# A change to a kernel

A Trainium2 kernel in Tile for eight cores. Each change is traced through the code before it is run; then its result is given, and at the end why.

## The inputs

From the reference program:

~~~python
kernel_name = 'mk_metaformer_d1_conv_nchw256_r2_adef15'
~~~

The reference program's inputs, by name, type and shape, before any split over the cores:

~~~text
x: bfloat16 [16, 128, 32, 32]
L0_conv_W_qkv: bfloat16 [384, 128]
L0_conv_W_out: bfloat16 [128, 128]
L0_conv_b_out: bfloat16 [128]
L0_conv_g_norm: bfloat16 [128]
L0_conv_g_out: bfloat16 [128]
L0_ffn_gate_w: bfloat16 [128, 8]
L0_ffn_gate_b: bfloat16 [8]
L0_ffn_W1: bfloat16 [8, 128, 256]
L0_ffn_b1: bfloat16 [8, 256]
L0_ffn_W2: bfloat16 [8, 256, 128]
L0_ffn_b2: bfloat16 [8, 128]
~~~

## The kernel

This version passes the check below. Parts that the changes do not touch are left out, as marked.

~~~python
import random
import numpy as np
from concourse import mybir, bass
from concourse.libnrt import PhysicalAddress, get_dma_mask_from_physical, logical_to_physical_core_id
F32 = mybir.dt.float32
F16 = mybir.dt.float16
I32 = mybir.dt.int32
BF = mybir.dt.bfloat16
AF = mybir.ActivationFunctionType
OP = mybir.AluOpType
AX = mybir.AxisListType
POOL = mybir.EngineType.Pool
SP = mybir.EngineType.SP
N = 1024
NT = 8
E = 8
SCALE = 32 ** -0.5
CORES = [list(range(8))]
WARM = 31.0
SPLIT = 0
X2 = [0, 1]
UPER = 5.0
WIDE, IMG0, PER = [(0, 0, 0), (0, 2, 2)], 4.0, 20.0
CHUNKS = [(0, 0, 512), (0, 512, 512), (1, 0, 256), (1, 256, 256), (1, 512, 256), (1, 768, 256)]
SINGLE = [(b,) for b in range(8)]
UP = [(0, 1), (2, 3), (4, 5)]
ACC = [(6,), (7,)]
def input_shard_spec():
    return {"x": (("core_a", "core_b", "hbm"), None, None, None)}
class Plan:
    LAT = 0.2
    def __init__(self, sources, starts, cold_until, warm_until, keep_warm):
        self.ops, self.sources, self.transfers = [], sources, []
        self.starts, self.cold_until = starts, cold_until
        self.warm_until, self.keep_warm = warm_until, keep_warm
    def op(self, eng, dur, fn, reads=(), writes=(), alloc=(), bonus=0.0, banks=SINGLE):
        durs = dur if isinstance(dur, dict) else {eng: dur}
        self.ops.append(dict(durs=durs, fn=fn, reads=list(reads), writes=list(writes), alloc=list(alloc), bonus=bonus, banks=banks))
    def link(self):
        ops = self.ops
        last_w, readers = {}, {}
        for i, o in enumerate(ops):
            o["deps"], o["succ"] = set(), set()
            for r in o["reads"]:
                if r in last_w:
                    o["deps"].add(last_w[r])
                else:
                    assert r in self.sources, r
            for w in o["writes"]:
                if w in last_w:
                    o["deps"].add(last_w[w])
                o["deps"].update(readers.get(w, ()))
            for r in o["reads"]:
                readers.setdefault(r, set()).add(i)
            for w in o["writes"]:
                last_w[w], readers[w] = i, set()
            o["deps"].discard(i)
            o["from"] = max([self.sources.get(r, 0.0) for r in o["reads"]], default=0.0)
        self.users = {}
        for i, o in enumerate(ops):
            for d in o["deps"]:
                ops[d]["succ"].add(i)
            for k in o["reads"] + o["writes"]:
                self.users.setdefault(k, set()).add(i)
        for o in reversed(ops):
            o["prio"] = min(o["durs"].values()) + max([ops[s]["prio"] + self.LAT for s in o["succ"]], default=0.0)
# ... lines 67 to 119 left out
    def cost(self, end):
        received = stored = 0.0
        for i, r, s in self.transfers:
            received = max(end[i][0], received) + r
            stored = max(received + 1.0, stored) + s
        return stored
# ... lines 126 to 150 left out
def kernel(tc, ins, outs):
# ... lines 152 to 155 left out
    HALF = N // 2
    halves = [slice(0, HALF), slice(HALF, N)]
    chunks = CHUNKS
    with (
# ... lines 160 to 162 left out
        tc.tile_pool(name="dr", bufs=1, space=bass.MemoryType.DRAM) as dr,
    ):
        recv = [cst.tile([128, 7, w], BF, name=f"recv{i}") for i, (_, _, w) in enumerate(chunks)]
        with tc.collective(replica_groups=CORES, shared_outs=[r[:] for r in recv], sems=len(chunks)) as cc:
            xs = [cst.tile([128, N], BF, name=f"x{b}") for b in range(nb)]
            xv = [x_in[b].rearrange("c h w -> c (h w)") for b in range(nb)]
            cen, eye, neg, head = (cst.tile([128, 128], F16, name=k) for k in ("cen", "eye", "neg", "head"))
            hcol = cst.tile([128, 4], F16, name="hcol")
            wq = cst.tile([128, 3, 128], BF, name="wq")
            wo = cst.tile([128, 128], BF, name="wo")
            gnorm = cst.tile([128, 1], BF, name="gnorm")
            bout = cst.tile([128, 1], BF, name="bout")
            gout = cst.tile([128, 1], BF, name="gout")
            gate = cst.tile([128, E], BF, name="gate")
            gate_last = cst.tile([128, E], BF, name="gate_last")
            gatep = cst.tile([128, E], F16, name="gatep")
            b2 = cst.tile([128, 128], BF, name="b2")
            w1 = cst.tile([128, E, 256], BF, name="w1")
            w1_last = cst.tile([128, E, 256], BF, name="w1_last")
            w1p = cst.tile([128, E, 256], F16, name="w1p")
            expo = cst.tile([128, 1], F32, name="expo")
            w2 = cst.tile([128, 2 * E, 128], BF, name="w2")
# ... lines 185 to 198 left out
            nc.sync.dma_start(out=gate_last[:], in_=ins["L0_ffn_gate_w"][127, :].partition_broadcast(128))
            nc.sync.dma_start(out=w1[:], in_=ins["L0_ffn_W1"].rearrange("e c h -> c e h"))
            nc.sync.dma_start(out=w1_last[:], in_=ins["L0_ffn_W1"][:, 127, :].partition_broadcast(128))
            gz = cst.tile([128, 1], F32, name="gz")
            last = slice(96, 128)
            one_one = float(np.array([1.0, 1.0], np.float16).view(np.float32)[0])
            nc.gpsimd.memset(b2[:], 0.0)
            nc.sync.dma_start(out=b2[0:E, :], in_=ins["L0_ffn_b2"][:, :])
            nc.sync.dma_start(out=w2[:], in_=ins["L0_ffn_W2"].rearrange("e (j p) c -> p (e j) c", j=2))
            nc.gpsimd.memset(expo[:], -0.5)
            nc.gpsimd.dma_start(out=gatep[127:128, :], in_=ins["L0_ffn_gate_b"][:].unsqueeze(0))
            nc.gpsimd.dma_start(out=w1p[127:128, :, :], in_=ins["L0_ffn_b1"][:, :].unsqueeze(0))
            ones = cst.tile([128, 128], F16, name="ones")
            nc.vector.memset(ones[:], 1.0)
            x2s = [cst.tile([128, N], F16, name=f"x2{b}") for b in range(nb)]
            xns = [cst.tile([128, N], F16, name=f"xn{b}") for b in range(nb)]
            cwbs = [cst.tile([128, E, N], F16, name=f"cwb{b}") for b in range(nb)]
            cw8s = [cst.tile([128, N], F16, name=f"cw8{b}") for b in range(nb)]
            for t in xns:
                nc.vector.memset(t[last, :].bitcast(F32), one_one)
            nc.vector.tensor_scalar(cen[:], eye[:], -1.0 / 128, None, op0=OP.add)
            nc.vector.tensor_scalar(neg[:], eye[:], -1.0, None, op0=OP.mult)
            nc.vector.memset(head[:], 0.0)
            nc.vector.memset(hcol[:], 0.0)
# ... lines 223 to 228 left out
            biases = cst.tile([128, 6], F32, name="biases")
            for i in range(3):
                nc.vector.memset(biases[:, i:i + 1], lnbias[i])
                nc.vector.memset(biases[:, 3 + i:4 + i], expbias[i])
            cen, eye, neg, head, hcol, one1 = cen[:], eye[:], neg[:], head[:], hcol[:], ones[:, 0:1]
            wT = cst.tile([128, 3, 128], F16, name="wT")
            woT = cst.tile([128, 128], F16, name="woT")
            sp_id = nc.sync.partition_id()
            gf = cst.tile([128, 1], F32, name="gf")
            nc.vector.tensor_copy(gf[:], gnorm[:])
            for t in cw8s:
                nc.vector.memset(t[:], 0.0)
            boutf = cst.tile([128, 1], F32, name="boutf")
            bout32 = cst.tile([128, 1], F32, name="bout32")
            wide = WIDE
            N_HS = 22
            rbufs = [[wk.tile([128, HALF], F32, name=f"r{h}_{b}") if 1 in wide[b] else None for h in range(2)] for b in range(nb)]
            wg = cst.tile([128, 3, 128], F16, name="wg")
            zs = [None] * nb
            def mm_ns(*cols):
                return sum(max(0.027, c * 0.000514) for c in cols)
            def weights(plan):
                def project(T):
                    for j in range(3):
                        nc.tensor.matmul(T["wps"][:, 128 * j:128 * j + 128], wq[:, j, :], eye, start=True, stop=True)
                plan.op("PE", mm_ns(128, 128, 128), project, ["wq", "K"], ["wps"], ["wps"])
                plan.op(None, {"ACT": 0.464, "DVE": 0.47}, {"ACT": lambda T: nc.scalar.activation(
                    wg[:].rearrange("p j c -> p (j c)"), T["wps"][:, 0:384], AF.Copy, scale=gf[:]), "DVE": lambda T: nc.vector.tensor_scalar(
                    wg[:].rearrange("p j c -> p (j c)"), T["wps"][:, 0:384], gf[:], None, op0=OP.mult)}, ["wps", "gf"], ["wg"], (), 30.0)
                plan.op("PE", mm_ns(384), lambda T: nc.tensor.matmul(
                    T["wcs"][:, 0:384], cen, wg[:].rearrange("p j c -> p (j c)"), start=True, stop=True), ["wg", "K"], ["wcs"], ["wcs"])
                plan.op(None, {"ACT": 0.371, "DVE": 0.47}, {"ACT": lambda T: nc.scalar.copy(wT[:].rearrange("p j c -> p (j c)"), T["wcs"][:, 0:384]),
                    "DVE": lambda T: nc.vector.tensor_copy(wT[:].rearrange("p j c -> p (j c)"), T["wcs"][:, 0:384])}, ["wcs"], ["wT"], (), 30.0)
                plan.op("PE", mm_ns(128), lambda T: nc.tensor.matmul(T["wos"][:, 0:128], wo[:], eye, start=True, stop=True), ["wo", "K"], ["wos"], ["wos"])
                plan.op(None, {"ACT": 0.158, "DVE": 0.2}, {"ACT": lambda T: nc.scalar.copy(woT[:], T["wos"][:, 0:128]), "DVE": lambda T: nc.vector.tensor_copy(woT[:], T["wos"][:, 0:128])}, ["wos"], ["woT"])
                for e in range(0, E, 2):
                    plan.op("POOL", 1.105, lambda T, e=e: nc.gpsimd.tensor_tensor(
                        w1p[0:127, e:e + 2, :], w1[0:127, e:e + 2, :], w1_last[0:127, e:e + 2, :], op=OP.subtract), ["w1"], [f"w1p{e}"])
                def biases_out(T):
                    nc.gpsimd.tensor_copy(boutf[:], bout[:])
                    nc.gpsimd.tensor_scalar(gz[:], gout[:], 32 * 128 ** 0.5, None, op0=OP.mult)
                    nc.gpsimd.tensor_tensor(bout32[:], boutf[:], gz[:], op=OP.mult)
                plan.op("POOL", 0.6, biases_out, ["bout"], ["boutf"])
                plan.op("POOL", 0.2, lambda T: nc.gpsimd.tensor_tensor(gatep[0:127, :], gate[0:127, :], gate_last[0:127, :], op=OP.subtract), ["gate"], ["gatep"])
            def conv(b, plan, bonus):
                xt = xs[b]
                n_ = lambda s: f"{s}{b}"
                def op(eng, dur, fn, reads, writes, alloc=()):
                    fix = lambda l: [k if k in plan.sources or k in ("wT", "woT", "wg", "table", "gatep", "boutf") else n_(k) for k in l]
                    bind = lambda f: lambda T: f(lambda k: T[n_(k)])
                    fn = {e: bind(f) for e, f in fn.items()} if isinstance(fn, dict) else bind(fn)
                    plan.op(eng, dur, fn, fix(reads), fix(writes), fix(alloc), bonus)
                def evac(dst, src, reads, writes, w=512, bias=None, scale=1.0):
                    dur = {"ACT": 0.051 + w * 0.000833 + (0.093 if bias is not None else 0.0), "DVE": 0.07 + w * (0.00104 if bias is None else 0.00127)}
                    if bias is None:
                        act, dve = lambda P: nc.scalar.copy(dst, src(P)), lambda P: nc.vector.tensor_copy(dst, src(P))
                    else:
                        act = lambda P: nc.scalar.activation(dst, src(P), AF.Identity, bias=bias[1], scale=scale)
                        dve = lambda P: nc.vector.tensor_scalar(dst, src(P), bias[0], scale, op0=OP.add, op1=OP.mult)
                    op(None, dur, {"ACT": act, "DVE": dve}, reads, writes)
                def sb(name, shape, dt):
                    return wk.tile(shape, dt, name=f"{name}_{b}")
                def both(name, dt, w=HALF):
                    return [sb(f"{name}{h}", [128, w], dt) for h in range(2)]
                tok = lambda src, t: src[t // 4][:, (t % 4) * 128:(t % 4 + 1) * 128]
                def inverse_wide(sq_t, key, kind, h):
                    n = f"{kind}{h}"
                    r = rbufs[b][h]
                    op("PE", mm_ns(512), lambda P: nc.tensor.matmul(P(f"S{n}")[:], ones[:], sq_t[:], start=True, stop=True), [key], [f"S{n}"], [f"S{n}"])
                    op("ACT", 0.571, lambda P: nc.scalar.activation(r[:], P(f"S{n}")[:], AF.Ln, scale=lnscale[kind], bias=biases[:, kind:kind + 1]), [f"S{n}"], [f"r{n}"])
                    op("ACT", 0.614 if kind == 0 else 0.520, lambda P: nc.scalar.activation(
                        r[:], r[:], AF.Exp, scale=-0.5, bias=biases[:, 3:4] if kind == 0 else 0.0), [], [f"r{n}", f"rp{kind}{h}"])
                    return r
                sq = both("sq", BF)
                for h in range(2):
                    op("PE", mm_ns(512), lambda P, h=h: nc.tensor.matmul(P(f"xc{h}")[:], cen, xt[:, halves[h]], start=True, stop=True),
                       ["K", f"xin{b}{h}"], [f"xc{h}"], [f"xc{h}"])
                    op("ACT", 0.478, lambda P, h=h: nc.scalar.activation(sq[h][:], P(f"xc{h}")[:], AF.Square), [f"xc{h}"], [f"sq{h}"])
                def spread(rows, key, h, ps, heads=False):
                    def go(P):
                        for t in range(4):
                            lhs = rows[:, 128 * t:128 * t + 128] if heads else rows[:, t:t + 1].to_broadcast([128, 128])
                            nc.tensor.matmul(P(ps)[:, t * 128:(t + 1) * 128], lhs, eye, start=True, stop=True)
                    op("PE", mm_ns(*[128] * 4), go, [key, "K"], [ps], [ps])
                def replicate(rows, key, h, name):
                    t = sb(f"{name}{h}", [128, 512], F16)
                    go = lambda v: lambda P: v.tensor_copy(t[:].rearrange("p (a d) -> p a d", d=32), rows[:].unsqueeze(2).to_broadcast([128, 16, 32]))
                    op(None, {"POOL": 0.55, "DVE": 0.34}, {"POOL": go(nc.gpsimd), "DVE": go(nc.vector)}, [key], [f"{name}{h}"])
                    return t
                def inverse(sq_t, key, kind, h, ps_out):
                    n = f"{kind}{h}"
                    ps, var, rp = f"s{n}", sb(f"var{n}", [128, 4], F32), sb(f"rp{n}", [128, 4], F16)
                    def sums(P):
                        for t in range(4):
                            nc.tensor.matmul(P(ps)[:, t:t + 1], sq_t[:, t * 128:(t + 1) * 128], one1, start=True, stop=True)
                    op("PE", mm_ns(*[1] * 4), sums, [key, "K"], [ps], [ps])
                    dst = var if kind == 0 else rp
                    if wide[b][kind] == 2:
                        scale, eps = ((1.0 / 128, 1e-18 / 128), (1024.0, 1024e-12), (1.0 / 128, 1e-5))[kind]
                        op("DVE", 0.073, lambda P: nc.vector.tensor_scalar(var[:], P(ps)[:, 0:4], scale, eps, op0=OP.mult, op1=OP.add), [ps], [f"var{n}"])
                        op("POOL", 0.983, lambda P: nc.gpsimd.tensor_tensor(dst[:], var[:], expo[:].to_broadcast([128, 4]), op=OP.pow), [f"var{n}"], [f"pw{n}"])
                    else:
                        op("ACT", 0.15, lambda P: nc.scalar.activation(var[:], P(ps)[:, 0:4], AF.Ln, scale=lnscale[kind], bias=biases[:, kind:kind + 1]), [ps], [f"var{n}"])
# ... lines 332 to 336 left out
                        op("DVE", 0.073, lambda P: nc.vector.tensor_scalar(rp[:], var[:], 6e4, None, op0=OP.min), [f"pw{n}"], [out])
# ... lines 338 to 342 left out
                        op("DVE", 0.602, lambda P, h=h, r=r: nc.vector.tensor_tensor(xr[h][:], xt[:, halves[h]], r[:], op=OP.mult), [f"r0{h}"], [f"xr{h}"])
                    else:
                        inverse(sq[h], f"sq{h}", 0, h, f"rb{h}")
                        op("DVE", 0.602, lambda P, h=h: nc.vector.tensor_tensor(xr[h][:], xt[:, halves[h]], P(f"rb{h}")[:], op=OP.mult), [f"rb{h}"], [f"xr{h}"])
# ... lines 347 to 350 left out
                    def qt(P, h=h):
                        for t in range(4):
                            nc.tensor.matmul(P(f"qt{h}")[:, t * 128:(t + 1) * 128], tok(xr, 4 * h + t), wT[:, 0, :], start=True, stop=True)
                    op("PE", mm_ns(*[128] * 4), qt, [f"xr{h}", "wT"], [f"qt{h}"], [f"qt{h}"])
                    op("DVE", 0.598, lambda P, h=h: nc.vector.tensor_reduce(
                        qm[h][:], P(f"qt{h}")[:].rearrange("p (a d) -> p a d", d=32), axis=AX.X, op=OP.max), [f"qt{h}"], [f"qm{h}"])
# ... lines 357 to 359 left out
                    op("DVE", 0.598, lambda P, h=h: nc.vector.tensor_reduce(mk2[:, h:h + 1], P(f"kp{h}")[:], axis=AX.X, op=OP.max), [f"kp{h}"], [f"mk2{h}"])
                op("DVE", 0.069, lambda P: nc.vector.tensor_tensor(mk[:], mk2[:, 0:1], mk2[:, 1:2], op=OP.max), ["mk20", "mk21"], ["mk"])
# ... lines 362 to 364 left out
                    def qs(P, h=h):
                        for t in range(4):
                            ts = slice(t * 128, (t + 1) * 128)
                            nc.tensor.matmul(P(f"q{h}")[:, ts], wT[:, 0, :], xr[h][:, ts], start=True, stop=False)
                            nc.tensor.matmul(P(f"q{h}")[:, ts], qmr[h][:, ts], neg, start=False, stop=True)
# ... lines 370 to 372 left out
                for h in range(2):
                    def ks(P, h=h):
                        for t in range(4):
                            o = P(f"kt{h}")[:, t * 128:(t + 1) * 128]
                            nc.tensor.matmul(o, tok(xr, 4 * h + t), wT[:, 1, :], start=True, stop=False)
                            nc.tensor.matmul(o, mk[:].to_broadcast([128, 128]), neg, start=False, stop=True)
                    op("PE", mm_ns(*[128] * 8), ks, [f"xr{h}", "wT", "mk", "K2"], [f"kt{h}"], [f"kt{h}"])
                    def vs(P, h=h):
                        for t in range(4):
                            nc.tensor.matmul(P(f"v{h}")[:, t * 128:(t + 1) * 128], tok(xr, 4 * h + t), wT[:, 2, :], start=True, stop=True)
                    op("PE", mm_ns(*[128] * 4), vs, [f"xr{h}", "wT"], [f"v{h}"], [f"v{h}"])
                    evac(vt[h][:].rearrange("p t c -> p (t c)"), lambda P, h=h: P(f"v{h}")[:], [f"v{h}"], [f"vt{h}"])
                if b and SPLIT:
                    op("ACT", 1.283, lambda P: nc.scalar.preload_act_table_set("natural_log_exp_and_others"), ["q0", "q1", "kt0", "kt1"], ["table"])
                dep = ["table"] if b and SPLIT else []
                for h in range(2):
                    op("ACT", 0.478, lambda P, h=h: nc.scalar.activation(eq[h][:], P(f"q{h}")[:], AF.Exp), [f"q{h}"] + dep, [f"eq{h}"])
                for h in range(2):
                    op("ACT", 0.478, lambda P, h=h: nc.scalar.activation(ek[h][:].rearrange("p t c -> p (t c)"), P(f"kt{h}")[:], AF.Exp), [f"kt{h}"] + dep, [f"ek{h}"])
                if b and SPLIT:
                    op("ACT", 1.283, lambda P: nc.scalar.preload_act_table_set("gelu_and_others"), ["eq0", "eq1", "ek0", "ek1"], ["table"])
                rs = [sb(f"rs{h}", [128, 16], F16) for h in range(2)]
                for h in range(2):
                    def qsum(P, h=h):
                        for t in range(4):
                            nc.tensor.matmul(P(f"sS{h}")[:, 4 * t:4 * t + 4], eq[h][:, t * 128:(t + 1) * 128], hcol, start=True, stop=True)
                    op("PE", mm_ns(*[4] * 4), qsum, [f"eq{h}", "K"], [f"sS{h}"], [f"sS{h}"])
                    def recip(P, h=h):
                        with nc.allow_low_precision(reason="fp16 operand of a matmul"):
                            nc.vector.reciprocal(rs[h][:], P(f"sS{h}")[:, 0:16])
                    op("DVE", 0.17, recip, [f"sS{h}"], [f"rs{h}"])
                qn = eq
                for h in range(2):
                    spread(replicate(rs[h], f"rs{h}", h, "rsr"), f"rsr{h}", h, f"rq{h}", True)
                    op("DVE", 0.602, lambda P, h=h: nc.vector.tensor_tensor(qn[h][:], eq[h][:], P(f"rq{h}")[:], op=OP.mult), [f"rq{h}", f"eq{h}"], [f"qn{h}"])
                def context(P):
                    for t in range(NT):
                        nc.tensor.matmul(P("cp")[:, 0:128], vt[t // 4][:, t % 4, :], ek[t // 4][:, t % 4, :], start=(t == 0), stop=(t == NT - 1))
                    for t in range(NT):
                        nc.tensor.matmul(P("cp")[:, 128:129], ek[t // 4][:, t % 4, :], one1, start=(t == 0), stop=(t == NT - 1))
                op("PE", mm_ns(*[128] * 8, *[1] * 8), context, ["ek0", "ek1", "vt0", "vt1", "K"], ["cp"], ["cp"])
                ctx, rk, g = sb("ctx", [128, 128], F16), sb("rk", [128, 1], F32), sb("g", [128, 128], F16)
                op("DVE", 0.202, lambda P: nc.vector.scalar_tensor_tensor(ctx[:], P("cp")[:, 0:128], SCALE, head, op0=OP.mult, op1=OP.mult), ["cp", "K2"], ["ctx"])
                op("DVE", 0.071, lambda P: nc.vector.reciprocal(rk[:], P("cp")[:, 128:129]), ["cp"], ["rk"])
                op("PE", mm_ns(128), lambda P: nc.tensor.matmul(P("gp")[:, 0:128], ctx[:], woT[:], start=True, stop=True), ["ctx", "woT"], ["gp"], ["gp"])
                op("DVE", 0.258, lambda P: nc.vector.tensor_scalar(g[:], P("gp")[:, 0:128], rk[:], None, op0=OP.mult), ["gp", "rk"], ["g"])
                sy, z = sq, both("z", F16)
                yb = [t[:].rearrange("p t c -> p (t c)") for t in vt]
                zs[b] = z
                for h in range(2):
                    op("PE", mm_ns(512), lambda P, h=h: nc.tensor.matmul(P(f"y{h}")[:], g[:], qn[h][:], start=True, stop=True), ["g", f"qn{h}"], [f"y{h}"], [f"y{h}"])
                    op("ACT", 0.571, lambda P, h=h: nc.scalar.activation(sy[h][:], P(f"y{h}")[:], AF.Square, bias=boutf[:]), [f"y{h}", "boutf"], [f"sy{h}"])
                    if wide[b][1] != 1:
                        evac(yb[h], lambda P, h=h: P(f"y{h}")[:], [f"y{h}", "boutf", f"sy{h}"], [f"yb{h}"], bias=(boutf[:], bout32[:]), scale=gz[:])
                for h in range(2):
                    if wide[b][1] == 1:
                        r = inverse_wide(sy[h], f"sy{h}", 1, h)
                        op("DVE", 0.663, lambda P, h=h, r=r: nc.vector.scalar_tensor_tensor(z[h][:], P(f"y{h}")[:], boutf[:], r[:], op0=OP.add, op1=OP.mult),
                           [f"y{h}", f"r1{h}", "boutf"], [f"z{h}"])
                    else:
                        inverse(sy[h], f"sy{h}", 1, h, f"ry{h}")
                        op("DVE", 0.602, lambda P, h=h: nc.vector.tensor_tensor(z[h][:], yb[h], P(f"ry{h}")[:], op=OP.mult), [f"yb{h}", f"ry{h}"], [f"z{h}"])
                sx, xc2, xn = sq, xr, xns[b]
                for h in range(2):
                    def centre(P, h=h):
                        if X2[b]:
                            nc.tensor.matmul(P(f"xd{h}")[:], cen, x2s[b][:, halves[h]], start=True, stop=True)
                            return
                        nc.tensor.matmul(P(f"xd{h}")[:], cen, xt[:, halves[h]], start=True, stop=False)
                        nc.tensor.matmul(P(f"xd{h}")[:], cen, z[h][:], start=False, stop=True)
                    if X2[b]:
                        add = lambda v: lambda P, h=h: v.tensor_tensor(x2s[b][:, halves[h]], z[h][:], xt[:, halves[h]], op=OP.add)
                        op(None, {"DVE": 0.34, "POOL": 1.1}, {"DVE": add(nc.vector), "POOL": add(nc.gpsimd)}, [f"z{h}"], [f"x2{h}"])
                    op("PE", mm_ns(512) if X2[b] else mm_ns(512, 512), centre, [f"x2{h}" if X2[b] else f"z{h}", "K"], [f"xd{h}"], [f"xd{h}"])
                    op("ACT", 0.478, lambda P, h=h: nc.scalar.activation(sx[h][:], P(f"xd{h}")[:], AF.Square), [f"xd{h}"], [f"sx{h}"])
                    if wide[b][2] != 1:
                        evac(xc2[h][:], lambda P, h=h: P(f"xd{h}")[:], [f"xd{h}", f"sx{h}"], [f"xcs{h}"])
                for h in range(2):
                    if wide[b][2] == 1:
                        r = inverse_wide(sx[h], f"sx{h}", 2, h)
                        op("DVE", 0.602, lambda P, h=h, r=r: nc.vector.tensor_tensor(xn[0:127, halves[h]], P(f"xd{h}")[0:127, :], r[0:127, :], op=OP.mult), [f"xd{h}", f"r2{h}"], [f"xn{h}"])
                    else:
                        inverse(sx[h], f"sx{h}", 2, h, f"rx{h}")
                        op("DVE", 0.602, lambda P, h=h: nc.vector.tensor_tensor(xn[0:127, halves[h]], xc2[h][0:127, :], P(f"rx{h}")[0:127, :], op=OP.mult), [f"xcs{h}", f"rx{h}"], [f"xn{h}"])
                yield
                sh = [128, NT, E]
                m8, d, p, top = (sb(k, sh, F32) for k in ("m8", "d", "p", "top"))
                lg = lambda P: P("lp")[:, 0:64].rearrange("p (t e) -> p t e", e=E)
                s = sb("s", [128, NT], F32)
                cw, cs = sb("cw", [128, E, NT], F16), sb("cs", [64, 128], F16)
                def logits(P):
                    for t in range(NT):
                        nc.tensor.matmul(P("lp")[:, 8 * t:8 * t + 8], xn[:, t * 128:(t + 1) * 128], gatep[:], start=True, stop=True)
                op("PE", mm_ns(*[8] * 8), logits, ["xn0", "xn1", "gatep"], ["lp"], ["lp"])
                m1 = sb("m1", [128, NT], F32)
                op("DVE", 0.135, lambda P: nc.vector.tensor_reduce(m1[:], lg(P), axis=AX.X, op=OP.max), ["lp"], ["m1"])
                op("DVE", 0.135, lambda P: nc.vector.tensor_tensor(d[:], lg(P), m1[:].unsqueeze(2).to_broadcast(sh), op=OP.subtract), ["lp", "m1"], ["d"])
                def maxes(P):
                    for t in range(NT):
                        nc.vector.max(m8[:, t, :], P("lp")[:, 8 * t:8 * t + 8])
                op("DVE", 0.6, maxes, ["lp"], ["m8"])
                th, den = sb("th", sh, F32), sb("den", sh, F32)
                op("ACT", 0.147, lambda P: nc.scalar.activation(th[:], d[:], AF.Tanh, scale=0.5), ["d", "table"], ["th"])
                op("DVE", 0.102, lambda P: nc.vector.tensor_scalar(den[:], th[:], -1.0, 1.0, op0=OP.mult, op1=OP.add), ["th"], ["den"])
                op("DVE", 0.469, lambda P: nc.vector.reciprocal(den[:], den[:]), [], ["den"])
                op("DVE", 0.135, lambda P: nc.vector.scalar_tensor_tensor(p[:], th[:], 1.0, den[:], op0=OP.add, op1=OP.mult), ["th", "den"], ["p"])
                op("DVE", 0.135, lambda P: nc.vector.tensor_tensor(top[:], lg(P), m8[:, :, 1:2].to_broadcast(sh), op=OP.is_ge), ["lp", "m8"], ["top"])
                op("DVE", 0.135, lambda P: nc.vector.tensor_reduce(s[:], p[:], axis=AX.X, op=OP.add), ["p"], ["s"])
                op("DVE", 0.135, lambda P: nc.vector.tensor_tensor(top[:], top[:], p[:], op=OP.mult), ["p"], ["top"])
                op("DVE", 0.119, lambda P: nc.vector.reciprocal(s[:], s[:]), [], ["s"])
                op("DVE", 0.135, lambda P: nc.vector.tensor_tensor(
                    cw[:].rearrange("p e t -> p t e"), top[:], s[:].unsqueeze(2).to_broadcast(sh), op=OP.mult), ["top", "s"], ["cw"])
                op("PE", mm_ns(128), lambda P: nc.tensor.matmul(P("ct")[0:64, 0:128], cw[:].rearrange("p e t -> p (e t)"), eye, start=True, stop=True),
                   ["cw", "K"], ["ct"], ["ct"])
                evac(cs[:], lambda P: P("ct")[0:64, 0:128], ["ct"], ["cs"], 128)
                cd = dr.tile([E, N], F16, name=f"cd{b}")
                op("SP", 2.2, lambda P: nc.sync.dma_start(out=cd[:].rearrange("e (t p) -> (e t) p", t=NT), in_=cs[:]), ["cs"], ["cd"])
                for e in range(E):
                    op("SP", 0.38, lambda P, e=e: nc.sync.dma_start(out=cwbs[b][:, e, :], in_=cd[e, :].partition_broadcast(128)), ["cd"], [f"ie{e}"])
                    op("DMA", 2.3 if e == 0 else 0.8, lambda P: None, [f"ie{e}"], [f"cwe{e}"])
                    if e == 1:
                        op("SP", 0.38, lambda P: nc.sync.dma_start(out=cw8s[b][0:E, :], in_=cd[:]), ["cd"], ["ie8"])
                        op("DMA", 0.05, lambda P: None, ["ie8"], ["cw8"])
            def deliver(i, o):
                b, lo, w = chunks[i]
                for arm in tc.SwitchCoreId([POOL], n=512):
                    rank = arm.logical % 8
                    root = logical_to_physical_core_id(arm.logical - rank, arm.node_id_4, trn_type="TRN2")
                    mask = get_dma_mask_from_physical(arm.pa.phys, root)
                    if rank == 0:
                        base = arm.logical
                        n_in = sum(get_dma_mask_from_physical(logical_to_physical_core_id(base + r, arm.node_id_4, trn_type="TRN2"), root).bit_count() for r in range(1, 8))
                        cc.wait_entry_barrier(synchronizes=[recv[i][:]])
                        cc.wait_inc(cc.sems[i], n_in, acquire=[recv[i][:]])
                        continue
                    to = PhysicalAddress.from_phys(root)
                    cc.remote_dma(recv[i][:, rank - 1, :], o[:], remote_sem=cc.sems[i], pid=to.pnc,
                                  routing_id=arm.pa.rid, dma_engine_mask=mask)
                with tc.If(sp_id == 0):
                    nc.sync.dma_start(out=out_v[b, :, 0:1, lo:lo + w], in_=o[:].unsqueeze(1))
                    nc.sync.dma_start(out=out_v[b, :, 1:8, lo:lo + w], in_=recv[i][:])
            units = [0]
            def moe(plan, i, bonus, ahead):
                b, lo, w = chunks[i]
                xn, cwb = xns[b], cwbs[b]
                n = HALF // w
                half = lo // HALF
                v = slice(lo, lo + w)
                acc = f"acc{i}"
                mm = mm_ns(*[w] * (2 * n))
                def add(eng, dur, fn, reads, writes, alloc=(), banks=SINGLE, first=False):
                    plan.op(eng, dur, fn, reads, writes, alloc, ahead if first else bonus, banks)
                for e0 in range(0, E, n):
                    u = units[0]
                    units[0] += 1
                    hs = hpool.tile([128, 2 * n, w], F16, name="hs", bufs=N_HS)
                    def up(T, e0=e0, u=u):
                        for k in range(2 * n):
                            nc.tensor.matmul(T[f"H{u}"][:, k * w:(k + 1) * w], w1p[:, e0 + k // 2, (k % 2) * 128:(k % 2 + 1) * 128], xn[:, v], start=True, stop=True)
                    def down(T, e0=e0, hs=hs):
                        for k in range(2 * n):
                            nc.tensor.matmul(T[acc][:, 0:w], w2[:, 2 * e0 + k, :], hs[:, k, :], start=(e0 + k == 0), stop=False)
                    add("PE", mm, up, [f"xn{half}{b}"] + [f"w1p{e}" for e in range(e0 // 2 * 2, e0 + n, 2)] + (["table"] if u > 1 or SPLIT else []), [f"H{u}"], [f"H{u}"], UP, True)
                    add("ACT", 0.904, lambda T, u=u, hs=hs: nc.scalar.activation(hs[:].rearrange("p k w -> p (k w)"), T[f"H{u}"][:], AF.Gelu),
                        [f"H{u}", "table"], [f"hs{u % N_HS}"], first=True)
                    def scale(T, e0=e0, hs=hs):
                        h4 = hs[:].rearrange("p (e j) w -> p e j w", j=2)
                        nc.vector.tensor_tensor(h4, h4, cwb[:, e0:e0 + n, v].unsqueeze(2).to_broadcast([128, n, 2, w]), op=OP.mult)
                    add("DVE", 0.602, scale,
                        [f"cwe{e}{b}" for e in range(e0, e0 + n)], [f"hs{u % N_HS}"])
                    add("PE", mm, down, [f"hs{u % N_HS}"] + ([acc] if e0 else []), [acc], [] if e0 else [acc], ACC)
                    yield
                add("PE", mm_ns(w), lambda T: nc.tensor.matmul(T[acc][:, 0:w], b2[:], cw8s[b][:, v], start=False, stop=True), [f"cw8{b}", acc], [acc])
                o = cst.tile([128, w], BF, name=f"o{b}_{lo}")
                add("DVE", 0.07 + w * 0.00104, lambda T: nc.vector.tensor_tensor(o[:], T[acc][:, 0:w], x2s[b][:, v], op=OP.add), [acc, f"x2{half}{b}"], [f"o{i}"])
                plan.transfers.append((len(plan.ops) - 1, 0.5 + w * 0.0049, max(1.46, w * 0.0057)))
                plan.op("POOL", 0.9 + w * 0.0049, lambda T: deliver(i, o), [f"o{i}", f"den{nb - 1}"] + [f"ie{e}{nb - 1}" for e in range(E + 1)] + [f"x2{h}{c}" for h in range(2) for c in range(nb)], [f"sent{i}"] , (), bonus)
            with tc.psum_pool(name="ps", bufs=1) as ps:
                sources = {"K": 1.9, "xin00": 2.5, "xin01": 2.9, "gf": 3.05, "wq": 3.9, "K2": 2.5, "xin10": 4.6, "xin11": 4.6, "wo": 5.3,
                           "w1": 9.2, "bout": 4.8, "gate": 5.6}
                dummy = ps.tile([128, 512], F32, name="dummy", offset=2048 * 7)
                def keep_warm(n, w=128):
                    for _ in range(n):
                        nc.tensor.matmul(dummy[:, 0:w], ones[:], ones[:, 0:1].to_broadcast([128, w]), start=True, stop=True)
                keep_warm(4, 512)
                keep_warm(1, 256)
                plan = Plan(sources, {"DVE": 4.1, "POOL": 4.0}, 5.1, WARM, keep_warm)
                weights(plan)
                gens = [conv(b, plan, IMG0 * (nb - 1 - b)) for b in range(nb)]
                def gelu_table(images):
                    plan.op("ACT", 1.283, lambda T: nc.scalar.preload_act_table_set("gelu_and_others"),
                            [f"{k}{b}" for b in images for k in ["eq0", "eq1", "ek0", "ek1"] + [f"rp{k}{h}" for k in range(3) for h in range(2) if wide[b][k] != 2]] +
                            ["rp001", "rp011"], ["table"])
                def residual(b):
                    for h in range(0 if X2[b] else 2):
                        plan.op("POOL", 1.1, lambda T, b=b, h=h: nc.gpsimd.tensor_tensor(
                            x2s[b][:, halves[h]], zs[b][h][:], xs[b][:, halves[h]], op=OP.add), [f"z{h}{b}"], [f"x2{h}{b}"], (), -5.0)
                ffns = [moe(plan, i, -10.0 - PER * i, -10.0 - UPER * i) for i in range(len(chunks))]
                next(gens[0])
                next(gens[1])
                if SPLIT:
                    gelu_table([0])
                    next(gens[0], None)
                    for _ in range(SPLIT):
                        next(ffns[0])
                next(gens[1])
                if not SPLIT:
                    gelu_table([0, 1])
                    next(gens[0], None)
                next(gens[1], None)
                residual(0)
                residual(1)
# ... lines 585 to 587 left out
                plan.run(lambda name, banks: ps.tile([128, 512 * len(banks)], F32, name=f"p_{name}", offset=2048 * banks[0]), 60)
                sched.__exit__(None, None, None)
~~~

## The check

Each version is built for the chip and then run in the instruction-level simulator with its race detector on. The run must end, and the outputs must be finite and agree with the reference within bounds. A version can fail by a data race, a semaphore race, a deadlock, NaN or inf, wrong values, a read of memory that it has not written, or a refusal by the build. The simulator fills memory that was never written with NaN and refuses most reads of bytes that still belong to an earlier tile. Tile gives a tile its slot at its first write; tiles of one tag take their slots in the order in which the code first writes them, while other ready work may be reordered; a deadlock over slots is found when the kernel is built. The race detector takes semaphore waits and drains, with what follows from them, as order. Queue order serves between TensorE's matmuls and transposes, except in the row-tile case below; on another engine it does not order a compute instruction's write after an earlier compute instruction's read, whatever the distance. It also counts as data races, when nothing orders them, two engines on one PSUM bank and 32-partition quadrant, reads included; two matmuls from different row tiles of one tiling mode into one bank and quadrant; and two Pool instructions in which different Q7 cores both read or both write the same 16 partitions, the cores being counted from each operand's start partition. A wait on an engine's compute instruction covers its earlier compute instructions. Most reads of SBUF or PSUM bytes last written under another tensor's name are refused, padding included.

## Change 1, to the kernel above

~~~diff
--- before.py
+++ after.py
@@ -16,11 +16,15 @@
 E = 8
 SCALE = 32 ** -0.5
 CORES = [list(range(8))]
-WARM = 31.0
+WARM = 27.0
 SPLIT = 0
-X2 = [0, 1]
+X2 = [0, 0]
+W1_AT = 9.2
+RPOOL = 1
+SQP = [(0, 0), (1, 0)]
+SPOOL, SEVERY = 2, 1
 UPER = 5.0
-WIDE, IMG0, PER = [(0, 0, 0), (0, 2, 2)], 4.0, 20.0
+WIDE, IMG0, PER = [(0, 0, 0), (1, 2, 2)], 4.0, 20.0
 CHUNKS = [(0, 0, 512), (0, 512, 512), (1, 0, 256), (1, 256, 256), (1, 512, 256), (1, 768, 256)]
 SINGLE = [(b,) for b in range(8)]
 UP = [(0, 1), (2, 3), (4, 5)]
@@ -239,7 +243,7 @@
             for t in cw8s:
                 nc.vector.memset(t[:], 0.0)
             boutf = cst.tile([128, 1], F32, name="boutf")
-            bout32 = cst.tile([128, 1], F32, name="bout32")
+            ceng = cst.tile([128, 128], F16, name="ceng")
             wide = WIDE
             N_HS = 22
             rbufs = [[wk.tile([128, HALF], F32, name=f"r{h}_{b}") if 1 in wide[b] else None for h in range(2)] for b in range(nb)]
@@ -267,7 +271,7 @@
                 def biases_out(T):
                     nc.gpsimd.tensor_copy(boutf[:], bout[:])
                     nc.gpsimd.tensor_scalar(gz[:], gout[:], 32 * 128 ** 0.5, None, op0=OP.mult)
-                    nc.gpsimd.tensor_tensor(bout32[:], boutf[:], gz[:], op=OP.mult)
+                    nc.gpsimd.tensor_scalar(ceng[:], cen, gz[:], None, op0=OP.mult)
                 plan.op("POOL", 0.6, biases_out, ["bout"], ["boutf"])
                 plan.op("POOL", 0.2, lambda T: nc.gpsimd.tensor_tensor(gatep[0:127, :], gate[0:127, :], gate_last[0:127, :], op=OP.subtract), ["gate"], ["gatep"])
             def conv(b, plan, bonus):
@@ -278,13 +282,13 @@
                     bind = lambda f: lambda T: f(lambda k: T[n_(k)])
                     fn = {e: bind(f) for e, f in fn.items()} if isinstance(fn, dict) else bind(fn)
                     plan.op(eng, dur, fn, fix(reads), fix(writes), fix(alloc), bonus)
-                def evac(dst, src, reads, writes, w=512, bias=None, scale=1.0):
-                    dur = {"ACT": 0.051 + w * 0.000833 + (0.093 if bias is not None else 0.0), "DVE": 0.07 + w * (0.00104 if bias is None else 0.00127)}
+                def evac(dst, src, reads, writes, w=512, bias=None):
+                    dur = {"ACT": 0.051 + w * 0.000833 + (0.093 if bias is not None else 0.0), "DVE": 0.07 + w * 0.00104}
                     if bias is None:
                         act, dve = lambda P: nc.scalar.copy(dst, src(P)), lambda P: nc.vector.tensor_copy(dst, src(P))
                     else:
-                        act = lambda P: nc.scalar.activation(dst, src(P), AF.Identity, bias=bias[1], scale=scale)
-                        dve = lambda P: nc.vector.tensor_scalar(dst, src(P), bias[0], scale, op0=OP.add, op1=OP.mult)
+                        act = lambda P: nc.scalar.activation(dst, src(P), AF.Identity, bias=bias)
+                        dve = lambda P: nc.vector.tensor_scalar(dst, src(P), bias, None, op0=OP.add)
                     op(None, dur, {"ACT": act, "DVE": dve}, reads, writes)
                 def sb(name, shape, dt):
                     return wk.tile(shape, dt, name=f"{name}_{b}")
@@ -421,9 +425,12 @@
                 zs[b] = z
                 for h in range(2):
                     op("PE", mm_ns(512), lambda P, h=h: nc.tensor.matmul(P(f"y{h}")[:], g[:], qn[h][:], start=True, stop=True), ["g", f"qn{h}"], [f"y{h}"], [f"y{h}"])
-                    op("ACT", 0.571, lambda P, h=h: nc.scalar.activation(sy[h][:], P(f"y{h}")[:], AF.Square, bias=boutf[:]), [f"y{h}", "boutf"], [f"sy{h}"])
-                    if wide[b][1] != 1:
-                        evac(yb[h], lambda P, h=h: P(f"y{h}")[:], [f"y{h}", "boutf", f"sy{h}"], [f"yb{h}"], bias=(boutf[:], bout32[:]), scale=gz[:])
+                    if SQP[b][0]:
+                        evac(yb[h], lambda P, h=h: P(f"y{h}")[:], [f"y{h}", "boutf"], [f"yb{h}"], bias=boutf[:])
+                        op("POOL", 1.1, lambda P, h=h: nc.gpsimd.tensor_tensor(sy[h][:], yb[h], yb[h], op=OP.mult), [f"yb{h}"], [f"sy{h}"])
+                    else:
+                        op("ACT", 0.571, lambda P, h=h: nc.scalar.activation(sy[h][:], P(f"y{h}")[:], AF.Square, bias=boutf[:]), [f"y{h}", "boutf"], [f"sy{h}"])
+                        evac(yb[h], lambda P, h=h: P(f"y{h}")[:], [f"y{h}", "boutf", f"sy{h}"], [f"yb{h}"], bias=boutf[:])
                 for h in range(2):
                     if wide[b][1] == 1:
                         r = inverse_wide(sy[h], f"sy{h}", 1, h)
@@ -439,13 +446,16 @@
                             nc.tensor.matmul(P(f"xd{h}")[:], cen, x2s[b][:, halves[h]], start=True, stop=True)
                             return
                         nc.tensor.matmul(P(f"xd{h}")[:], cen, xt[:, halves[h]], start=True, stop=False)
-                        nc.tensor.matmul(P(f"xd{h}")[:], cen, z[h][:], start=False, stop=True)
+                        nc.tensor.matmul(P(f"xd{h}")[:], ceng[:], z[h][:], start=False, stop=True)
                     if X2[b]:
-                        add = lambda v: lambda P, h=h: v.tensor_tensor(x2s[b][:, halves[h]], z[h][:], xt[:, halves[h]], op=OP.add)
-                        op(None, {"DVE": 0.34, "POOL": 1.1}, {"DVE": add(nc.vector), "POOL": add(nc.gpsimd)}, [f"z{h}"], [f"x2{h}"])
+                        add = lambda v: lambda P, h=h: v.scalar_tensor_tensor(x2s[b][:, halves[h]], z[h][:], gz[:], xt[:, halves[h]], op0=OP.mult, op1=OP.add)
+                        op(None, {"DVE": 0.602, "POOL": 1.1}, {"DVE": add(nc.vector), "POOL": add(nc.gpsimd)}, [f"z{h}"], [f"x2{h}"])
                     op("PE", mm_ns(512) if X2[b] else mm_ns(512, 512), centre, [f"x2{h}" if X2[b] else f"z{h}", "K"], [f"xd{h}"], [f"xd{h}"])
-                    op("ACT", 0.478, lambda P, h=h: nc.scalar.activation(sx[h][:], P(f"xd{h}")[:], AF.Square), [f"xd{h}"], [f"sx{h}"])
-                    if wide[b][2] != 1:
+                    if SQP[b][1]:
+                        evac(xc2[h][:], lambda P, h=h: P(f"xd{h}")[:], [f"xd{h}"], [f"xcs{h}"])
+                        op("POOL", 1.1, lambda P, h=h: nc.gpsimd.tensor_tensor(sx[h][:], xc2[h][:], xc2[h][:], op=OP.mult), [f"xcs{h}"], [f"sx{h}"])
+                    else:
+                        op("ACT", 0.478, lambda P, h=h: nc.scalar.activation(sx[h][:], P(f"xd{h}")[:], AF.Square), [f"xd{h}"], [f"sx{h}"])
                         evac(xc2[h][:], lambda P, h=h: P(f"xd{h}")[:], [f"xd{h}", f"sx{h}"], [f"xcs{h}"])
                 for h in range(2):
                     if wide[b][2] == 1:
@@ -460,6 +470,8 @@
                 lg = lambda P: P("lp")[:, 0:64].rearrange("p (t e) -> p t e", e=E)
                 s = sb("s", [128, NT], F32)
                 cw, cs = sb("cw", [128, E, NT], F16), sb("cs", [64, 128], F16)
+                def either(dve, pool, fn, reads, writes):
+                    op(None, {"DVE": dve, "POOL": pool} if RPOOL else {"DVE": dve}, {"DVE": lambda P: fn(nc.vector), "POOL": lambda P: fn(nc.gpsimd)}, reads, writes)
                 def logits(P):
                     for t in range(NT):
                         nc.tensor.matmul(P("lp")[:, 8 * t:8 * t + 8], xn[:, t * 128:(t + 1) * 128], gatep[:], start=True, stop=True)
@@ -473,12 +485,12 @@
                 op("DVE", 0.6, maxes, ["lp"], ["m8"])
                 th, den = sb("th", sh, F32), sb("den", sh, F32)
                 op("ACT", 0.147, lambda P: nc.scalar.activation(th[:], d[:], AF.Tanh, scale=0.5), ["d", "table"], ["th"])
-                op("DVE", 0.102, lambda P: nc.vector.tensor_scalar(den[:], th[:], -1.0, 1.0, op0=OP.mult, op1=OP.add), ["th"], ["den"])
+                either(0.102, 0.2, lambda v: v.tensor_scalar(den[:], th[:], -1.0, 1.0, op0=OP.mult, op1=OP.add), ["th"], ["den"])
                 op("DVE", 0.469, lambda P: nc.vector.reciprocal(den[:], den[:]), [], ["den"])
-                op("DVE", 0.135, lambda P: nc.vector.scalar_tensor_tensor(p[:], th[:], 1.0, den[:], op0=OP.add, op1=OP.mult), ["th", "den"], ["p"])
+                either(0.135, 0.25, lambda v: v.scalar_tensor_tensor(p[:], th[:], 1.0, den[:], op0=OP.add, op1=OP.mult), ["th", "den"], ["p"])
                 op("DVE", 0.135, lambda P: nc.vector.tensor_tensor(top[:], lg(P), m8[:, :, 1:2].to_broadcast(sh), op=OP.is_ge), ["lp", "m8"], ["top"])
                 op("DVE", 0.135, lambda P: nc.vector.tensor_reduce(s[:], p[:], axis=AX.X, op=OP.add), ["p"], ["s"])
-                op("DVE", 0.135, lambda P: nc.vector.tensor_tensor(top[:], top[:], p[:], op=OP.mult), ["p"], ["top"])
+                either(0.135, 0.2, lambda v: v.tensor_tensor(top[:], top[:], p[:], op=OP.mult), ["p"], ["top"])
                 op("DVE", 0.119, lambda P: nc.vector.reciprocal(s[:], s[:]), [], ["s"])
                 op("DVE", 0.135, lambda P: nc.vector.tensor_tensor(
                     cw[:].rearrange("p e t -> p t e"), top[:], s[:].unsqueeze(2).to_broadcast(sh), op=OP.mult), ["top", "s"], ["cw"])
@@ -535,10 +547,11 @@
                     add("PE", mm, up, [f"xn{half}{b}"] + [f"w1p{e}" for e in range(e0 // 2 * 2, e0 + n, 2)] + (["table"] if u > 1 or SPLIT else []), [f"H{u}"], [f"H{u}"], UP, True)
                     add("ACT", 0.904, lambda T, u=u, hs=hs: nc.scalar.activation(hs[:].rearrange("p k w -> p (k w)"), T[f"H{u}"][:], AF.Gelu),
                         [f"H{u}", "table"], [f"hs{u % N_HS}"], first=True)
-                    def scale(T, e0=e0, hs=hs):
+                    def scale(v_, e0=e0, hs=hs):
                         h4 = hs[:].rearrange("p (e j) w -> p e j w", j=2)
-                        nc.vector.tensor_tensor(h4, h4, cwb[:, e0:e0 + n, v].unsqueeze(2).to_broadcast([128, n, 2, w]), op=OP.mult)
-                    add("DVE", 0.602, scale,
+                        v_.tensor_tensor(h4, h4, cwb[:, e0:e0 + n, v].unsqueeze(2).to_broadcast([128, n, 2, w]), op=OP.mult)
+                    on = i < SPOOL and e0 // n % SEVERY == 0
+                    add(None, {"DVE": 0.602, "POOL": 2.21} if on else {"DVE": 0.602}, {"DVE": lambda T, f=scale: f(nc.vector), "POOL": lambda T, f=scale: f(nc.gpsimd)},
                         [f"cwe{e}{b}" for e in range(e0, e0 + n)], [f"hs{u % N_HS}"])
                     add("PE", mm, down, [f"hs{u % N_HS}"] + ([acc] if e0 else []), [acc], [] if e0 else [acc], ACC)
                     yield
@@ -549,7 +562,7 @@
                 plan.op("POOL", 0.9 + w * 0.0049, lambda T: deliver(i, o), [f"o{i}", f"den{nb - 1}"] + [f"ie{e}{nb - 1}" for e in range(E + 1)] + [f"x2{h}{c}" for h in range(2) for c in range(nb)], [f"sent{i}"] , (), bonus)
             with tc.psum_pool(name="ps", bufs=1) as ps:
                 sources = {"K": 1.9, "xin00": 2.5, "xin01": 2.9, "gf": 3.05, "wq": 3.9, "K2": 2.5, "xin10": 4.6, "xin11": 4.6, "wo": 5.3,
-                           "w1": 9.2, "bout": 4.8, "gate": 5.6}
+                           "w1": W1_AT, "bout": 4.8, "gate": 5.6}
                 dummy = ps.tile([128, 512], F32, name="dummy", offset=2048 * 7)
                 def keep_warm(n, w=128):
                     for _ in range(n):
@@ -565,8 +578,8 @@
                             ["rp001", "rp011"], ["table"])
                 def residual(b):
                     for h in range(0 if X2[b] else 2):
-                        plan.op("POOL", 1.1, lambda T, b=b, h=h: nc.gpsimd.tensor_tensor(
-                            x2s[b][:, halves[h]], zs[b][h][:], xs[b][:, halves[h]], op=OP.add), [f"z{h}{b}"], [f"x2{h}{b}"], (), -5.0)
+                        plan.op("POOL", 1.1, lambda T, b=b, h=h: nc.gpsimd.scalar_tensor_tensor(
+                            x2s[b][:, halves[h]], zs[b][h][:], gz[:], xs[b][:, halves[h]], op0=OP.mult, op1=OP.add), [f"z{h}{b}"], [f"x2{h}{b}"], (), -5.0)
                 ffns = [moe(plan, i, -10.0 - PER * i, -10.0 - UPER * i) for i in range(len(chunks))]
                 next(gens[0])
                 next(gens[1])
~~~

### Trace

1. Hunks in order.
 - Constants: `WARM` 27, `X2 = [0, 0]`, `RPOOL`, `SQP`, `SPOOL`, `SEVERY`, `W1_AT`; `WIDE[1]` becomes (1, 2, 2).
 - `bout32` goes; `ceng` [128,128] F16 comes.
 - `biases_out` writes `ceng = cen * gz` on Pool.
 - `evac` loses `scale` and takes one bias AP.
 - The y block: `yb` is no longer scaled by `gz`; with `SQP[b][0]` the square moves to Pool.
 - `centre` uses `ceng` against z; the x2 add multiplies z by `gz`; `sx` gets an `SQP[b][1]` arm.
 - `either` lets Pool take three routing ops (den, p, top).
 - `scale` of the `hs` tile may run on Pool for chunks 0 and 1.
 - `W1_AT` equals the old 9.2.
 - `residual` becomes a `scalar_tensor_tensor` on Pool.

2. `WIDE[1][0] = 1` brings `inverse_wide` to life, since no entry was 1 before. `rbufs[1]` gets two [128,512] F32 tiles, 4 KiB a partition; `r{h}_1` exists because `1 in wide[b]`. For h = 0 the ops are a matmul into `S001` reading `sq01`, then Ln writing `r001`, then Exp with reads `[]` and writes `r001`, `rp001`. Does Exp follow Ln? In `link`, `if w in last_w: o["deps"].add(last_w[w])` on `r001` gives the edge. The consumer reads `f"r0{h}"`, which becomes `r001`, whose last writer is Exp. The branch head is in the left-out lines 338-342, but the consumer line is printed.

3. Operands of that path: lhsT `ones[:]` F16 and rhs `sq` BF, output 512 F32 columns, one bank. With ones as lhsT each output row is the column sum on all 128 partitions, which is what `xt * r` needs. Ln uses `lnscale[0]` and `biases[:, 0:1]`, as the narrow path does; Exp takes `biases[:, 3:4]`. `biases` is written column by column by the memsets in setup. The narrow branch's own Exp is partly left out, so the constants cannot be compared in full, but `expbias` column 3 is stored for kind 0.

4. Could Ln/Exp land after the Gelu table load? `gelu_table([0, 1])` lists `rp{k}{h}` for every kind whose `wide` is not 2, so `rp001` and `rp011` are included, and both are written by `inverse_wide`. The names exist before the op is linked because `next(gens[1])` ran first. Closed.

5. Space: plus 4 KiB for r, less the two 1 KiB replicate tiles that kind 0 of image 1 no longer makes, plus 256 bytes for `ceng`. About 2 KiB of growth; the total cannot be formed from the printed lines.

6. The `gz` algebra. Before, `yb = (y + bout) * gz`, so z held the scaled branch. Now `yb = y + bout` and z = yb * ry. Every reader of z must apply `gz`: `centre` uses `ceng` as lhsT, with ceng[k,m] = cen[k,m]·gz[k], so the output is the sum over k of cen[k,m]·gz[k]·z[k], as wanted. `residual` computes z·gz + x. The x2 add in the conv is dead with `X2 = [0, 0]` and has the same form. No reader is missed. `bout32` has no reader left: both `evac` calls pass `boutf[:]`.

7. Ranges: `gz` = gout·362, so the diagonal of `ceng` is about 359·gout, finite in F16. z is y over 32 times its norm, about 0.003, a normal F16 number. `yb` in F16 is now unscaled, so precision could suffer if y were very small; F16 spacing near zero is about 6e-8, and `sy` in BF keeps the exponent range. The size of y cannot be had from the printed inputs; some risk of wrong values stays, small.

8. Is `ceng` written before `centre`? The centre op reads only `z{h}` and `K`. But z needs `yb{h}`, which needs `boutf`, and `biases_out` is one op writing gz, then ceng. `cen` there is already the AP from `cen, eye, ... = cen[:], ...`. Inside the op, gz feeds the next Pool instruction. The Trainium skill warns that Pool program order does not hold between Q7 cores; Tile inserts the waits, and each operand starts at partition 0, so each core stays on its own partitions.

9. The y block for b = 1: `evac` writes `yb` (the memory of `vt`) after y, which follows g and cp, the last reader of `vt`. Pool then squares `yb` into `sy` (memory of `sq`); the S-matmul that read `sq` is upstream through xr. Both operands are SBUF. The Trainium skill states that GpSimd cannot touch PSUM, so each new Pool op needs this test: `ceng` from cen and gz, passes; `sy` from yb, passes; den, p, top from th, den, top, p, all `sb` tiles, pass; the ones that use `lg(P)` remain `op("DVE", ...)`; `scale` has hs and cwb, passes; residual has z, gz, xs, passes.

10. Does `x2` have a writer before its readers? With `X2` zero, `residual(0)` and `residual(1)` add ops for `x20b`, `x21b`. The moe generators are created earlier but only advanced after it when `SPLIT` is 0 (lines 585-587 are left out), so `assert r in self.sources` should find the keys. `zs[b]` was set in the conv by then.

11. Routing: the den reciprocal writes `den` with no reads, ordered by `last_w`; p then reads it; `top` is written by `is_ge`, then multiplied in place with reads `["p"]`, ordered likewise. Whichever engine is picked, the emitted order holds and Tile adds the cross-engine waits.

12. `scale` on Pool: chunk 0 has w = 512, n = 1, AP [128,1,2,512]; middle unit u = 4 is alike; the last Pool unit is u = 15. For chunks 2-5 `on` is false and `durs` holds only DVE while the dict holds both functions; the choice lies in `run`, left out. `v` is still the slice, since the argument is `v_`, and `f=scale` binds per unit. The 22 `hs` slots: u = 22 shares a key with u = 0, so its Gelu follows `down(0)` in the plan; at most 22 are open, a slower Pool notwithstanding.

13. Could Pool block in `deliver` on rank 0 while its own needed work sits behind it? `deliver(0)` may precede chunk 1's Pool scales. Rank 0 then waits for ranks 1-7, whose sends of chunk 0 do not need rank 0's chunk 1. Routing and residual ops cannot be behind it: it reads `ie{e}1` and every `x2{h}{c}`. No cycle.

14. Is `scalar_tensor_tensor` legal on Pool? The Trainium skill does not say. All operands are SBUF, and in `residual` the scalar is a [128,1] F32 AP. This is the one new instruction on that engine, and the main build risk.

15. Weighing: nothing certain was found. The riskiest new access is the `ceng` read in `centre`, closed by the chain z, `yb`, `boutf`. Behind it stand the Pool instruction's legality (H) and F16 `yb` precision (F). The forecast is that the version passes.

Verdict before the run: it passes the check (chance of passing: 80 in 100).

### Result

The version was refused by the build.

~~~text
ValueError: I-676: Engine Pool is invalid for TensorScalarPtr instruction. Must be DVE. A scalar_tensor_tensor runs only on the Vector engine (DVE), and the compiler refuses the program. Use nc.vector.scalar_tensor_tensor
~~~

## Trying a fix

Step 14 named this fault: `scalar_tensor_tensor` on Pool, which I-676 reports as TensorScalarPtr and allows only on the DVE. The message cites no line. The live sites are `residual` and the `p` op under `either`; the dead x2 add repeats it. As `scalar_tensor_tensor` calls, all three need Vector.

~~~diff
--- before.py
+++ after.py
@@ -449,6 +449,5 @@
                         nc.tensor.matmul(P(f"xd{h}")[:], ceng[:], z[h][:], start=False, stop=True)
                     if X2[b]:
-                        add = lambda v: lambda P, h=h: v.scalar_tensor_tensor(x2s[b][:, halves[h]], z[h][:], gz[:], xt[:, halves[h]], op0=OP.mult, op1=OP.add)
-                        op(None, {"DVE": 0.602, "POOL": 1.1}, {"DVE": add(nc.vector), "POOL": add(nc.gpsimd)}, [f"z{h}"], [f"x2{h}"])
+                        op("DVE", 0.602, lambda P, h=h: nc.vector.scalar_tensor_tensor(x2s[b][:, halves[h]], z[h][:], gz[:], xt[:, halves[h]], op0=OP.mult, op1=OP.add), [f"z{h}"], [f"x2{h}"])
                     op("PE", mm_ns(512) if X2[b] else mm_ns(512, 512), centre, [f"x2{h}" if X2[b] else f"z{h}", "K"], [f"xd{h}"], [f"xd{h}"])
                     if SQP[b][1]:
@@ -488,5 +487,5 @@
                 either(0.102, 0.2, lambda v: v.tensor_scalar(den[:], th[:], -1.0, 1.0, op0=OP.mult, op1=OP.add), ["th"], ["den"])
                 op("DVE", 0.469, lambda P: nc.vector.reciprocal(den[:], den[:]), [], ["den"])
-                either(0.135, 0.25, lambda v: v.scalar_tensor_tensor(p[:], th[:], 1.0, den[:], op0=OP.add, op1=OP.mult), ["th", "den"], ["p"])
+                op("DVE", 0.135, lambda P: nc.vector.scalar_tensor_tensor(p[:], th[:], 1.0, den[:], op0=OP.add, op1=OP.mult), ["th", "den"], ["p"])
                 op("DVE", 0.135, lambda P: nc.vector.tensor_tensor(top[:], lg(P), m8[:, :, 1:2].to_broadcast(sh), op=OP.is_ge), ["lp", "m8"], ["top"])
                 op("DVE", 0.135, lambda P: nc.vector.tensor_reduce(s[:], p[:], axis=AX.X, op=OP.add), ["p"], ["s"])
@@ -579,5 +578,5 @@
                 def residual(b):
                     for h in range(0 if X2[b] else 2):
-                        plan.op("POOL", 1.1, lambda T, b=b, h=h: nc.gpsimd.scalar_tensor_tensor(
+                        plan.op("DVE", 0.602, lambda T, b=b, h=h: nc.vector.scalar_tensor_tensor(
                             x2s[b][:, halves[h]], zs[b][h][:], gz[:], xs[b][:, halves[h]], op0=OP.mult, op1=OP.add), [f"z{h}{b}"], [f"x2{h}{b}"], (), -5.0)
                 ffns = [moe(plan, i, -10.0 - PER * i, -10.0 - UPER * i) for i in range(len(chunks))]
~~~

No printed `scalar_tensor_tensor` can reach Pool after the patch. Operands, keys and dependencies stay the same, and no memory is added; only the plan's engine choices and order can shift. The refusal may have hidden another: the `ceng` `tensor_scalar` with the pointer `gz[:]` is still on Pool, though the message names only `scalar_tensor_tensor`. The roughly 2 KiB of SBUF growth and the F16 precision of the unscaled `yb` also remain untested. Chance of passing: 82 in 100.

The patched version passed the check.

The run confirms that no other build fault or race stood behind the refusal, though the patched version was not run on a chip. The patch cures the fault for the check and adds no order. It gives up Pool for `residual` and for `p`; no run tested the three hunks alone. The forecast's "roughly 2 KiB of SBUF growth" is wrong: the two new `r` tiles alone take 4 KiB a partition, with little to set against them.

## Why change 1 failed

The instruction form decides the case: the build accepts `scalar_tensor_tensor` on the Vector engine alone, wherever its operands lie. Before the change, `residual` was a plain Pool `tensor_tensor`, and the printed `scalar_tensor_tensor` calls were all on `nc.vector`. With `X2 = [0, 0]`, `residual` emits four of the refused calls on every schedule, whereas the two for `p`, one per image, reached Pool only if the planner picked it.

On a chip. The build refuses this version, so no program exists and nothing reaches a chip.

The trace in hindsight. Step 14 reached the right place but tested the operands alone: SBUF, and a [128,1] F32 scalar. Step 15 then weighed it as a mere risk and forecast a pass. Step 9 had listed the residual among the Pool ops that pass, testing for PSUM alone.

The printed code held a hint: every printed `scalar_tensor_tensor` of the earlier kernel was on `nc.vector`, while its printed Pool compute ops were `tensor_tensor`, `tensor_scalar`, `tensor_copy` and memsets.

Step 5 is off: `replicate` broadcasts rows of 16 columns, while `rp` has four, so kind 0 of image 1 likely never made the two 1 KiB replicate tiles that the step subtracts; part of that branch is left out. What the path drops in the printed lines is the small `var` and `rp` tiles, so the growth is about 4 KiB a partition, not 2.

Step 13 reaches a sound end from a false premise: `cc.wait_inc` as called here only declares that the semaphore will gain a count and holds no engine, so it does not block Pool on rank 0. That core's later accesses to `recv[i]`, here the store to `out_v`, wait for the count.

To carry over. When a change moves an op to Pool, check that the instruction itself exists on that engine as well as that its operands avoid PSUM; `scalar_tensor_tensor` is accepted on the Vector engine only.
